# A change to a kernel

A Trainium2 kernel in raw Bass. Each change is traced through the code before it is run; then its result is given, and at the end why.

## The inputs

From the reference program:

~~~python
kernel_name = 'mk_gps_d2_gnn_r8_e6cf32'
~~~

The reference program's inputs, by name, type and shape:

~~~text
x: float32 [1250, 512]
src: int32 [41250]
dst: int32 [41250]
L0_gnn_Ws_self: float32 [3, 512, 512]
L0_gnn_Ws_neigh: float32 [3, 512, 512]
L0_gnn_bs: float32 [3, 512]
L0_mix_Wq: float32 [512, 512]
L0_mix_Wkv: float32 [1024, 512]
L0_ffn_ln_g: float32 [512]
L0_ffn_ln_b: float32 [512]
L0_ffn_Wq: float32 [512, 512]
L0_ffn_Wk: float32 [512, 512]
L0_ffn_Wv: float32 [512, 512]
L0_ffn_Wo: float32 [512, 512]
L0_ffn_qn_g: float32 [64]
L0_ffn_kn_g: float32 [64]
L0_ffn_gate_W: float32 [512, 8]
L0_ffn_gate_b: float32 [8]
L0_ffn_W1: float32 [8, 512, 256]
L0_ffn_b1: float32 [8, 256]
L0_ffn_W2: float32 [8, 256, 512]
L0_ffn_b2: float32 [8, 512]
L1_gnn_weight: float32 [512, 512]
L1_mix_W_in: float32 [512, 512]
L1_mix_b_in: float32 [512]
L1_mix_Wq: float32 [64, 32]
L1_mix_Wk: float32 [64, 32]
L1_mix_Wv: float32 [64, 64]
L1_mix_W_out: float32 [512, 512]
L1_mix_b_out: float32 [512]
L1_ffn_router_w: float32 [512, 8]
L1_ffn_w1: float32 [8, 512, 256]
L1_ffn_b1: float32 [8, 256]
L1_ffn_w2: float32 [8, 256, 512]
L1_ffn_b2: float32 [8, 512]
~~~

## The kernel

This version passes the check below. Parts that the changes do not touch are left out, as marked.

~~~python
from contextlib import ExitStack
import numpy as np
import concourse.bass as bass
from concourse import mybir
F32 = mybir.dt.float32
F32R = mybir.dt.float32r
BF16 = mybir.dt.bfloat16
I32 = mybir.dt.int32
I16 = mybir.dt.int16
ALU = mybir.AluOpType
ACT = mybir.ActivationFunctionType
AX = mybir.AxisListType
N = 1250
D = 512
P = 125
# ... lines 16 to 19 left out
SUB = 3
CHUNKS = SUPERS * SUB
STRIDE = 3
PAD = (STRIDE - 1) * SUB
SPARE = STRIDE * SUB
W = 500
WINDOWS = N * T // W
# ... lines 27 to 32 stand in the diff
            return ctx.enter_context(nc.sbuf_tensor(name, shape, dt))
        self.nc = nc
        self.in_use = []
        self.named = 0
        self.adj = sb("adj", [128, T, N], F32R)
        self.x = sb("x", [128, T, D], F32)
        self.ident = sb("ident", [128, 128], F32)
# ... lines 40 to 42 left out
        self.gain = sb("gain", [128, 16], F32)
# ... lines 44 to 47 left out
        self.ps = ctx.enter_context(nc.psum_tensor("ps", [128, 8, 512], F32))
    def semaphore(self, name):
# ... lines 50 to 59 left out
        def sb(name, shape, dt):
            return ctx.enter_context(nc.sbuf_tensor(name, shape, dt))
# ... lines 62 to 75 left out
def stage_codes(c, m, x, src, dst):
# ... lines 77 to 80 left out
    wbase, low, high, meets = (m.marks[:, k, :] for k in range(4))
    marks = m.marks[:, 4:6, :].rearrange("p a w -> p (a w)")
    ends = m.few[0:2 * WINDOWS, 5:6]
    last, first, rows, before, bases, ones = (m.line[:, k, :] for k in range(6))
    loaded_x, loaded_e, const, iota, step, turned, maxed = map(c.semaphore, (
        "loaded_x", "loaded_e", "const", "iota", "step", "turned", "maxed"))
    LOCAL, CODE = 2 + (T - 1) + 1, 2 + (T - 1) + 2
    MARKS = CODE + 2 + 7
    CHUNKED = MARKS + 6
    with nc.Block() as block:
        @block.sync
# ... lines 92 to 99 stand in the diff
            nc.gpsimd.memset(c.ones[:], 1.0).then_inc(const, 1)
            nc.gpsimd.iota(wbase, [[W, WINDOWS]], base=0, channel_multiplier=0,
                           allow_small_or_imprecise_dtypes=True).then_inc(const, 1)
# ... lines 103 to 105 left out
            nc.gpsimd.affine_select(out=c.ident[:], in_=c.ident[:], compare_op=ALU.not_equal, fill=1.0, base=0,
# ... lines 107 to 113 left out
        def _(v):
# ... lines 115 to 133 left out
            v.wait_ge(turned, 6)
            for k in range(6):
                to = (m.lcol if k < 3 else m.gcol)[:, 0:CHUNKS].rearrange("p (s j) -> p s j", j=SUB)
                link(nc.vector.tensor_copy(to[:, :, k % 3], c.ps[0:P, k, 0:SUPERS]))
            v.wait_ge(turned, 7)
            nc.vector.tensor_reduce(ends, c.ps[0:2 * WINDOWS, 6, 0:SUPERS], AX.X, ALU.max).then_inc(maxed, 1)
            link(nc.vector.memset(ones, 1.0))
            v.wait_ge(turned, 8)
# ... lines 142 to 156 left out
        def _(pe):
            pe.wait_ge(const, 5)
            for k in range(6):
                pe.wait_ge(step, LOCAL if k < 3 else CODE)
                of = (local if k < 3 else code).rearrange("p (j e) -> p j e", j=SUB)
                nc.tensor.transpose(c.ps[0:P, k, 0:SUPERS], of[:, k % 3, :], c.ident[0:SUPERS, 0:SUPERS]).then_inc(turned, 1)
            pe.wait_ge(step, MARKS)
            nc.tensor.transpose(c.ps[0:2 * WINDOWS, 6, 0:SUPERS], marks, c.ident[0:SUPERS, 0:SUPERS]).then_inc(turned, 1)
            pe.wait_ge(maxed, 1)
            nc.tensor.transpose(c.ps[0:1, 7, 0:2 * WINDOWS], ends, c.ident[0:2 * WINDOWS, 0:2 * WINDOWS]).then_inc(turned, 1)
NORMAL_AT = 12
def stage_adjacency(c, m, nat):
    nc = c.nc
    minus_mean, squares, inverse, shift = (c.small[0:P, k:k + T] for k in range(0, 4 * T, T))
    hot, used, window_done, window_free, local_pool, local_act, squared, kept, moments, inverted = map(c.semaphore, (
# ... lines 172 to 174 left out
        made = engine.value_load(m.bounds[0:1, 1, w:w + 1], min_val=0, max_val=(CHUNKS + PAD) * (WINDOWS + 1))
        return (engine.snap(both >> 9).with_bounds(min_val=0, max_val=CHUNKS - SUB), engine.snap(both & 511).with_bounds(min_val=SUB, max_val=CHUNKS + PAD), made)
    with nc.Block() as block:
# ... lines 178 to 184 left out
        def _(v):
            for w in range(WINDOWS):
                first, end, made = bounds(v, w)
                with v.Fori(first, end, STRIDE * SUB) as r:
                    for j in range(STRIDE * SUB):
                        v.wait_ge(used, made + r + (j + 1))
                        nc.vector.tensor_scalar(m.code_hot[:, j, :], m.iota[:], m.gcol[:, bass.ds(r + j, 1)],
                                                float(-W * w), ALU.subtract, ALU.is_equal).then_inc(hot, 1)
                if w == NORMAL_AT:
                    v.wait_ge(moments, 2 * T + 2)
                    nc.vector.reciprocal(inverse, squares).then_inc(inverted, 1)
                    v.wait_ge(inverted, 1)
                    nc.vector.tensor_tensor(shift, minus_mean, inverse, ALU.mult).then_inc(inverted, 1)
# ... lines 198 to 219 left out
        def _(act):
            for i, k in enumerate(range(0, CHUNKS + PAD, 6)):
# ... lines 222 to 224 left out
                nc.scalar.activation(square, m.iota[:, 0:P], ACT.Square, scale=-1.0, bias=m.lcol[:, k:k + 1]).then_inc(squared, 1)
# ... lines 226 to 236 left out
            nc.scalar.activation(squares, squares, ACT.Sqrt, scale=1.0 / D, bias=c.eps[0:P, :]).then_inc(moments, 2)
            for w in range(WINDOWS):
                act.wait_ge(window_done, w + 1)
                if w >= 3:
                    act.wait_ge(kept, 16 * (w - 2))
                nc.scalar.activation(m.counts[:, w % 3],
                                     c.ps[0:P, w % 8, 0:W].rearrange("p (d t) -> p t d", t=T),
                                     ACT.Copy).then_inc(window_free, 1)
# ... lines 245 to 260 left out
        for to, of in loads:
# ... lines 262 to 270 left out
def stage_layernorm(c, nat, to, gains=None, loads=(), twice=False, taken=False):
    nc = c.nc
    of = c.x
# ... lines 274 to 276 left out
    with ExitStack() as s:
        stats_done, moments, shifted, rooted, inverted, loaded, normal, made, copied, low_done, scaled = map(c.semaphore, (
# ... lines 279 to 342 left out
        made, scalar_out, vector_out, scalar_step, vector_step, loaded = map(c.semaphore, (
            "made", "scalar_out", "vector_out", "scalar_step", "vector_step", "loaded"))
# ... lines 345 to 391 left out
def biased_to(to, bias, relu=False):
# ... lines 393 to 397 left out
def turned_product(w, of, rows, copy, kc=KC):
    return [(min(128, rows - 128 * m), n, [(w[:, k, 128 * m:min(rows, 128 * m + 128)], of[:, k, c0:c0 + n]) for k in range(kc)],
             copy(m, slice(c0, c0 + n))) for m in range((rows + 127) // 128) for c0, n in COLS]
def natural_product(of, w, copy, kc=KC):
# ... lines 402 to 406 left out
def stage_degrees(c, nat, loads):
# ... lines 408 to 410 left out
    with ExitStack() as s:
        v_done, p_done, most_done, loaded, made, copied = map(c.semaphore, ("v_done", "p_done", "most_done", "loaded", "made", "copied"))
# ... lines 413 to 456 left out
def stage_l0_mix(c, a, loads):
# ... lines 458 to 473 left out
    def to_v(t):
        def copy(e, ps, link):
            of, to = ps.rearrange("p (a q) -> p a q", a=4), vo[:, t, :, 0:128]
# ... lines 477 to 504 left out
        made, step, quotient, added = map(c.semaphore, ("made", "step", "quotient", "added"))
# ... lines 506 to 536 left out
def stage_elu(c, tiles, tmp):
    nc = c.nc
    with ExitStack() as s:
        made, low, exped, out = map(c.semaphore, ("made", "low", "exped", "out"))
# ... lines 541 to 556 left out
        def _(v):
            for g in range(len(tiles) + 2):
                if g < len(tiles):
                    rows, cols, _, to = tiles[g]
# ... lines 561 to 565 left out
                if g >= 2:
                    rows, cols, _, to = tiles[g - 2]
# ... lines 568 to 570 left out
def counted_sum(nc, ps, counts, parts, flip, exact, before=()):
# ... lines 572 to 575 left out
        ins = nc.tensor.matmul(ps, as_type(l), as_type(r), start=(k == 0), stop=(k == len(pairs) - 1))
# ... lines 577 to 583 left out
def stage_aggregate(c, of_t, to_t, u, b, w, loads, first):
# ... lines 585 to 587 left out
    with ExitStack() as s:
        made, mult, added, out, loaded, degrees = map(c.semaphore, ("made", "mult", "added", "out", "loaded", "degrees"))
# ... lines 590 to 605 left out
        def _(v):
            if first:
                nc.vector.reciprocal(c.inv_t, c.inv_t).then_inc(degrees, 1)
                out_n = c.out_n[0:P, :]
                nc.vector.tensor_reduce(out_n, c.adj[0:P].bitcast(F32), AX.X, ALU.add).then_inc(degrees, 1)
# ... lines 611 to 632 left out
def stage_aggregate_natural(c, of_t, u, b_all, w):
    nc = c.nc
    with ExitStack() as s:
        made, step, out, taken = map(c.semaphore, ("made", "step", "out", "taken"))
# ... lines 637 to 664 left out
def stage_split_product(c, of_t, w, u, scale=None, loads=()):
    nc = c.nc
    with ExitStack() as s:
        made, high, low, scaled, loaded = map(c.semaphore, ("made", "high", "low", "scaled", "loaded"))
# ... lines 669 to 671 left out
        def _(pe):
            for t in range(T):
                if t >= 8:
                    pe.wait_ge(low, t - 7)
# ... lines 676 to 680 left out
        def _(act):
            for t in range(T):
                act.wait_ge(made, t + 1)
                if scale is None:
                    nc.scalar.activation(u[0:P, 0, t, :], c.ps[0:P, t % 8, :], ACT.Copy).then_inc(high, 1)
                else:
                    value = c.scratch[0:P, t % 2, :]
                    if t >= 2:
                        act.wait_ge(low, t - 1)
                    nc.scalar.activation(value, c.ps[0:P, t % 8, :], ACT.Copy, scale=scale[:, t:t + 1]).then_inc(scaled, 1)
                    act.wait_ge(scaled, t + 1)
                    nc.scalar.activation(u[0:P, 0, t, :], value, ACT.Copy).then_inc(high, 1)
        @block.vector
        def _(v):
            for t in range(T):
                v.wait_ge(high, t + 1)
                value = c.ps[0:P, t % 8, :] if scale is None else c.scratch[0:P, t % 2, :]
                nc.vector.tensor_tensor(u[0:P, 1, t, :], value, u[0:P, 0, t, :].bitcast(F32), ALU.subtract).then_inc(low, 1)
def stage_turn_counts(c, rev, staged):
# ... lines 700 to 702 left out
    uses = [(len(tiles) + 3 - k) // 4 for k in range(4)]
    with ExitStack() as s:
        made, scalar_out, vector_out, placed0, placed1, placed2, placed3 = map(c.semaphore, (
            "made", "scalar_out", "vector_out", "placed0", "placed1", "placed2", "placed3"))
        placed = (placed0, placed1, placed2, placed3)
        block = s.enter_context(nc.Block())
        @block.tensor
        def _(pe):
            for g, (i, t0, n) in enumerate(tiles):
                if g >= 8:
                    pe.wait_ge(vector_out if g % 2 else scalar_out, (g - 8) // 2 + 1)
                for k in range(n):
                    ins = nc.tensor.transpose(c.ps[0:P, g % 8, k * P:(k + 1) * P], adj[:, t0 + k, P * i:P * i + P],
                                              c.ident[0:P, 0:P])
                ins.then_inc(made, 1)
        @block.scalar
        def _(act):
            for g in range(0, len(tiles), 2):
# ... lines 721 to 727 stand in the diff
            for g in range(1, len(tiles), 2):
# ... lines 729 to 743 stand in the diff
        made, step, out = map(c.semaphore, ("made", "step", "out"))
        block = s.enter_context(nc.Block())
        @block.tensor
        def _(pe):
            def program(exact):
                for g in range(T):
# ... lines 750 to 752 left out
                    counted_sum(nc, c.ps[0:P, g % 8, :], [rev[:, t, g * P:g * P + P] for t in range(T)],
# ... lines 754 to 774 left out
KEYS = [(0, 512), (512, 512), (1024, N - 1024)]
QUERIES = [(0, 4), (4, 4), (8, 2)]
HEADS = 8
PAIRS = HEADS // 2
TURNS = [(q, i0, ni, j) for q, (i0, ni) in enumerate(QUERIES) for j in range(i0 + ni)]
# ... lines 780 to 801 stand in the diff
SLOTS = len(SLOT)
class Attention:
    def __init__(self, c, outer, ctx):
        def sb(name, shape, dt=F32):
            return ctx.enter_context(c.nc.sbuf_tensor("attention_" + name, shape, dt))
        self.home = outer.enter_context(c.nc.sbuf_tensor("attention_home", [128, PAIRS, T * 128], F32))
        self.one = sb("one", [P, 128], F32R)[:, :]
# ... lines 809 to 816 left out
        self.peaks = c.small[0:P, 440:470].rearrange("p (i b) -> p i b", b=3)
        self.peak = c.small[0:P, 470:480]
        self.tiny = c.small[0:P, 480:481]
        self.sums = c.small[0:P, 112:272].rearrange("p (i h) -> p i h", h=HEADS)
        self.roots = c.small[0:P, 272:432].rearrange("p (i h) -> p i h", h=HEADS)
        self.qgain, self.kgain, self.gain = (c.gain[:, k:k + 1] for k in (8, 9, 10))
    def place_projection(self, nc, ctx):
        def sb(name, shape, dt=F32):
            return ctx.enter_context(nc.sbuf_tensor("attention_" + name, shape, dt))
        self.xt = sb("xt", [128, 2, KC, N], F32R)
        self.raw = sb("raw", [128, KC, D])
        self.w = sb("weights", [128, 2, 2, KC, D], F32R)
        self.passing = sb("passing", [128, 2, D])
# ... lines 830 to 836 stand in the diff
def stage_project(c, m, g, b, gain_loads, weights, kept):
    nc = c.nc
    mv, _ = moments_of(c)
    root, inverse, second = (c.small[0:P, a:a + 10] for a in (80, 90, 100))
    groups = [(t0, n, k) for t0, n in QUERIES for k in range(KC)]
    G = len(groups)
    with ExitStack() as s:
        (loaded_gains, loaded_w, stored, shifted, rooted, inverted, scaled, normal, turned, passed, high, low, consts, gained,
         split_high, split_low, projected, taken, raw_done, summed, head_root, head_inverse) = map(c.semaphore, (
             "loaded_gains", "loaded_w", "stored", "shifted", "rooted", "inverted", "scaled", "normal", "turned", "passed", "high",
# ... lines 847 to 852 left out
        def _(sp):
            for to, of in gain_loads:
                sp.dma_start(to, of).then_inc(loaded_gains, 16)
            for z, w in enumerate(weights):
                if z:
# ... lines 858 to 866 stand in the diff
            nc.gpsimd.memset(m.mask_t, 0.0).then_inc(consts, 1)
            nc.gpsimd.memset(m.tiny, 1e-12).then_inc(consts, 1)
            pool.wait_ge(consts, 3)
# ... lines 870 to 873 left out
            nc.gpsimd.memset(m.peaks, -3e38)
            nc.gpsimd.memset(m.split_v[0:P, :, :, 1, :], 1.0)
            def take_low(z):
                pool.wait_ge(split_high, z + 1)
                nc.gpsimd.tensor_tensor(m.w[:, z % 2, 1], m.raw[:], m.w[:, z % 2, 0].bitcast(F32), ALU.subtract).then_inc(split_low, 1)
# ... lines 879 to 887 left out
        def _(pe):
            for i, (t0, n, k) in enumerate(groups):
                pe.wait_ge(normal, t0 + n)
# ... lines 891 to 895 left out
                ins.then_inc(turned, 1)
            for i in range(3 * T):
# ... lines 898 to 900 left out
                if z == 0:
                    pe.wait_ge(low, KC * (min(t // 4, 2) + 1))
                    pe.wait_ge(passed, min(G + i - 7, G))
                if i >= 8:
                    pe.wait_ge(taken, i - 7)
# ... lines 906 to 909 left out
        def _(act):
            def split_weights(z):
# ... lines 912 to 914 left out
                nc.scalar.activation(m.w[:, z % 2, 0], m.raw[:], ACT.Copy).then_inc(split_high, 1)
# ... lines 916 to 923 left out
            for i, (t0, n, k) in enumerate(groups):
                if i == 4:
                    split_weights(0)
                act.wait_ge(turned, i + 1)
                if i >= 2:
                    act.wait_ge(low, i - 1)
                nc.scalar.activation(m.passing[:, i % 2, 0:n * P], c.ps[:, i % 8, 0:n * P], ACT.Identity, scale=g[:, k:k + 1],
                                     bias=b[:, k:k + 1]).then_inc(passed, 1)
            split_weights(1)
            for i in range(3 * T):
                z, t = divmod(i, T)
                ps = c.ps[0:P, (G + i) % 8, :]
                act.wait_ge(projected, i + 1)
                if z == 0:
                    nc.scalar.activation(m.split_v[0:P, t, :, 0:3:2, :], ps.rearrange("p (a b d) -> p a b d", a=PAIRS, b=2),
# ... lines 939 to 945 stand in the diff
                if i - T >= 2:
                    act.wait_ge(summed, i - T - 1)
                nc.scalar.activation(m.passing[0:P, i % 2, :], ps, ACT.Square).then_inc(taken, 1)
# ... lines 949 to 952 left out
        def _(v):
# ... lines 954 to 965 left out
            for t in range(T):
                nc.vector.tensor_scalar(m.nat[0:P, t, :], c.x[0:P, t, :], mv[:, t, 0:1], inverse[:, t:t + 1],
                                        ALU.subtract, ALU.mult).then_inc(normal, 1)
            v.wait_ge(loaded_gains, 16 * len(gain_loads))
            nc.vector.scalar_tensor_tensor(m.gain, m.kgain, 8.0, m.qgain, ALU.mult, ALU.mult).then_inc(gained, 1)
            for i, (t0, n, k) in enumerate(groups):
                here, cols = m.passing[:, i % 2, 0:n * P], slice(t0 * P, (t0 + n) * P)
                v.wait_ge(passed, i + 1)
                nc.vector.tensor_copy(m.xt[:, 0, k, cols], here).then_inc(high, 1)
                v.wait_ge(high, i + 1)
                nc.vector.tensor_tensor(m.xt[:, 1, k, cols], here, m.xt[:, 0, k, cols].bitcast(F32), ALU.subtract).then_inc(low, 1)
# ... lines 977 to 979 left out
            for i in range(2 * T):
                v.wait_ge(taken, T + i + 1)
                nc.vector.tensor_reduce(m.sums[:, i, :], m.passing[0:P, (T + i) % 2, :].rearrange("p (h d) -> p h d", h=HEADS),
                                        AX.X, ALU.add).then_inc(summed, 1)
                if i:
                    invert(i - 1)
            invert(2 * T - 1)
# ... lines 987 to 995 stand in the diff
            return slice(64 * (h % 2), 64 * (h % 2) + 64)
        def piece(k):
            i, b = PIECES[k]
            c0, n = KEYS[b]
            return i, c0, min(n, P * (i + 1) - c0)
# ... lines 1001 to 1015 stand in the diff
                    pool.wait_ge(rowed, 3 * h)
                nc.gpsimd.tensor_tensor(m.dm[:].rearrange("p (i q) -> p i q", q=P),
                                        c.ident[0:P, 0:P].unsqueeze(1).to_broadcast([P, T, P]),
                                        m.peak.unsqueeze(2).to_broadcast([P, T, P]), ALU.mult).then_inc(diag, 1)
            def divide(h, q):
                pool.wait_ge(inverted, 3 * (h // 2) + q + 1)
                here = m.ot[:, h // 2, columns(q)]
                nc.gpsimd.tensor_tensor(here, here, m.quotients[:, columns(q)], ALU.mult).then_inc(divided, 1)
            again(0)
            diagonal(0)
# ... lines 1026 to 1035 stand in the diff
                    divide(h, 1)
            divide(HEADS - 1, 2)
# ... lines 1038 to 1070 stand in the diff
                ins.then_inc(scored, 1)
            def peaks_row(h, b):
# ... lines 1073 to 1079 stand in the diff
                s0 = max(i0, j) * P
# ... lines 1081 to 1093 stand in the diff
                if j >= i0:
                    ins = nc.tensor.matmul(c.ps[0:P, at % 3, odd:odd + P], m.identb, m.mask_t, start=False, stop=True)
                ins.then_inc(made, 1)
            def weigh(at):
                h, g = divmod(at, STEPS)
# ... lines 1099 to 1101 left out
                pe.wait_ge(exped, at + 1)
                if j == 0 and 3 * h + q >= 2:
                    pe.wait_ge(taken, 2 * (3 * h + q - 1))
                nc.tensor.matmul(c.ps[:, 3 + (3 * h + q) % 2, s0 - i0 * P:s0 - i0 * P + w],
# ... lines 1106 to 1113 stand in the diff
                    for b in range(3):
                        peaks_row(h, b)
            for g in range(STEPS):
                prepare(0, g)
            turned_scores(0)
            turned_scores(1)
            for h in range(HEADS):
                for g in range(STEPS):
                    at = STEPS * h + g
                    if at + 2 < STEPS * HEADS:
                        turned_scores(at + 2)
                    if h + 1 < HEADS:
                        prepare(h + 1, g)
# ... lines 1127 to 1147 stand in the diff
                act.wait_ge(made, at + 1)
                if at >= 4:
                    act.wait_ge(weighed, at - 3)
                nc.scalar.activation(m.probs[:, at % 4, 0:w], c.ps[0:P, at % 3, w % 2:w % 2 + w], ACT.Exp).then_inc(exped, 1)
# ... lines 1152 to 1158 stand in the diff
                ps = c.ps[:, 3 + (3 * h + q) % 2, 0:QUERIES[q][1] * P]
# ... lines 1160 to 1167 stand in the diff
            for g in range(STEPS):
                prepare(0, g)
            exp(0)
            exp(1)
            for h in range(HEADS):
                for g in range(STEPS):
                    at = STEPS * h + g
                    if at + 2 < STEPS * HEADS:
                        exp(at + 2)
                    if h + 1 < HEADS:
# ... lines 1178 to 1180 left out
                            take(h, q)
                    if g == TAKE_AT[2] and h:
                        take(h - 1, 2)
# ... lines 1184 to 1202 stand in the diff
                if h:
                    v.wait_ge(diag, h)
                nc.vector.tensor_reduce(m.peak, m.peaks, AX.X, ALU.max).then_inc(peaked, 1)
            def invert(h, q):
                v.wait_ge(taken, 2 * (3 * h + q + 1))
# ... lines 1208 to 1220 stand in the diff
                prepare(0, g)
            for h in range(HEADS):
                for g in range(STEPS):
                    if h + 1 < HEADS:
# ... lines 1225 to 1231 left out
def stage_gate(c, logits, coef):
# ... lines 1233 to 1235 left out
    with ExitStack() as s:
        step, exped = (c.semaphore(n) for n in ("step", "exped"))
        block = s.enter_context(nc.Block())
        @block.vector
        def _(v):
# ... lines 1241 to 1243 left out
            v.wait_ge(exped, 1)
# ... lines 1245 to 1248 left out
        def _(act):
            act.wait_ge(step, 2)
            nc.scalar.activation(coef, coef, ACT.Exp).then_inc(exped, 1)
CAPACITY = 512
def stage_route(c, logits, coef, work):
# ... lines 1254 to 1256 left out
    expert, left, same, key, one, two, both, slots, keep, spare = (f[:, k] for k in range(10))
# ... lines 1258 to 1261 left out
    with ExitStack() as s:
        consts, step, counted, exped = map(c.semaphore, ("consts", "step", "counted", "exped"))
# ... lines 1264 to 1273 left out
        def _(v):
# ... lines 1275 to 1289 left out
            v.wait_ge(exped, 1)
# ... lines 1291 to 1304 left out
        def _(act):
            act.wait_ge(step, 5 + 3 + 5 + 2)
            nc.scalar.activation(e, d, ACT.Exp).then_inc(exped, 1)
# ... lines 1308 to 1319 left out
    def sb(self, part, shape, dt=F32):
        return self.ctx.enter_context(self.nc.sbuf_tensor(f"{self.name}_{part}", shape, dt))
# ... lines 1322 to 1332 left out
        ins = nc.tensor.matmul(ps, l, r, start=(k == 0), stop=(k == len(pairs) - 1))
    return ins
def stage_experts(c, y, m, w1_d, w2_d):
# ... lines 1336 to 1340 left out
    with ExitStack() as s:
# ... lines 1342 to 1348 left out
        def _(sp):
            with sp.Fori(1, 4) as i:
                for par in range(2):
                    sp.wait_ge(split_low, i * 4 + 2 * (par - 1))
                    for to, of in m.loads(i * 2 + par, par, w1_d, w2_d):
                        sp.dma_start(to, of).then_inc(loaded[par], 16)
        @block.gpsimd
        def _(pool):
            with pool.Fori(0, 4) as i:
                for par in range(2):
                    for k, half in enumerate(halves):
                        pool.wait_ge(split_high, i * 4 + (2 * par + k + 1))
                        nc.gpsimd.tensor_tensor(m.split[:, par, 1, half], m.raw[:, par, half], m.split[:, par, 0, half].bitcast(F32),
                                                ALU.subtract).then_inc(split_low, 1)
# ... lines 1363 to 1431 left out
        made, high_done, low_done, loaded = map(c.semaphore, ("made", "high_done", "low_done", "loaded"))
# ... lines 1433 to 1458 left out
def mixture(c, name, make_y, gate_w, gate_b, b1, w1, b2, w2, route, after=()):
# ... lines 1460 to 1465 left out
            def sb(part, shape, dt=F32):
                return gate.enter_context(nc.sbuf_tensor(f"{name}_{part}", shape, dt))
# ... lines 1468 to 1482 left out
            tiles_on_tensor(c, [(P, 80, ("turn", [lt[:, t * P:t * P + P] for t in range(T)]),
                                 copy_to(logits.rearrange("p t e -> p (t e)")))])
# ... lines 1485 to 1491 left out
def stage_weighted_biases(c, coef, b2, weights_k, biases_k):
    nc = c.nc
    high, low, again = slice(0, 8), slice(64, 72), slice(32, 40)
    with ExitStack() as s:
        zeroed, turned, split, high_done, low_done, made, added = map(c.semaphore, (
# ... lines 1497 to 1540 left out
def stage_split(c, of, to):
    nc = c.nc
    with ExitStack() as s:
        high = c.semaphore("high")
# ... lines 1545 to 1550 left out
def stage_queries_and_values(c, xm, wqv, qn, vn, ke):
# ... lines 1552 to 1554 left out
    with ExitStack() as s:
        made, scalar_out, vector_out, step, exped = map(c.semaphore, ("made", "scalar_out", "vector_out", "step", "exped"))
# ... lines 1557 to 1577 left out
        def _(v):
# ... lines 1579 to 1581 left out
            for g, (t, m) in enumerate(tiles):
                if g % 2 == 0:
                    continue
                if g == 25:
                    v.wait_ge(exped, 2)
# ... lines 1587 to 1592 left out
def stage_keys_and_queries(c, q, ke, kn, vn, kvb):
# ... lines 1594 to 1597 left out
    with ExitStack() as s:
        step, exped, turned, copied, made = map(c.semaphore, ("step", "exped", "turned", "copied", "made"))
        block = s.enter_context(nc.Block())
        @block.tensor
        def _(pe):
            for t in range(T):
                if t >= 6:
                    pe.wait_ge(copied, t - 5)
                for j in range(2):
                    ins = nc.tensor.transpose(c.ps[0:P, t % 6, 128 * j:128 * j + 128], ke[:, j, t * P:t * P + P], c.ident[:, :])
                ins.then_inc(turned, 1)
            for j in range(2):
                for t in range(T):
                    if j == 0:
                        pe.wait_ge(copied, t + 1)
# ... lines 1613 to 1616 left out
        def _(act):
            for t in range(T):
                act.wait_ge(turned, t + 1)
                nc.scalar.activation(kn[:, t, :], c.ps[0:P, t % 6, 0:256], ACT.Copy).then_inc(copied, 1)
            act.wait_ge(step, 2)
            nc.scalar.activation(q, q, ACT.Exp).then_inc(exped, 1)
# ... lines 1623 to 1628 left out
        def _(v):
# ... lines 1630 to 1632 left out
            v.wait_ge(exped, 1)
# ... lines 1634 to 1653 left out
    tiles_on_tensor(c, [(128, n * P, ("turn", [qn[:, t, 128 * g:128 * g + 128] for t in range(t0, t0 + n)]),
                         copy_to(qt[:, g, t0 * P:(t0 + n) * P])) for g in range(2) for t0, n in QUERIES])
# ... lines 1656 to 1672 left out
def layer0_graph(c, a):
    nc = c.nc
    with ExitStack() as ctx:
        def sb(within, name, shape, dt=F32):
            return within.enter_context(nc.sbuf_tensor("graph_" + name, shape, dt))
# ... lines 1678 to 1689 left out
        with ExitStack() as second:
# ... lines 1691 to 1696 left out
            for layer in range(3):
                slot, own_slot = (2 * layer) % 3, (2 * layer + 1) % 3
# ... lines 1699 to 1701 left out
                if later:
                    to = (ha, hb)[layer]
# ... lines 1704 to 1708 left out
def layer0_attention(c, a):
    nc = c.nc
    with ExitStack() as ctx:
        c.recycle()
        kept = nc.dram_tensor("kept_x", (N, D), F32, kind="Internal").ap().rearrange("(t p) d -> p t d", p=P)
        with ExitStack() as inner:
            m = Attention(c, ctx, inner)
            with ExitStack() as first:
# ... lines 1717 to 1722 left out
                stage_project(c, m, g, b, loads, [a["L0_ffn_Wv"], a["L0_ffn_Wk"], a["L0_ffn_Wq"]], kept)
# ... lines 1724 to 1727 left out
            c.recycle()
        def outputs(stack, y, loads):
            w = stack.enter_context(nc.sbuf_tensor("ffn_wo", [128, KC, D], F32))
# ... lines 1731 to 1737 stand in the diff
        def sb(within, name, shape, dt=F32):
            return within.enter_context(nc.sbuf_tensor("layer1_" + name, shape, dt))
        c.recycle()
        c.xt = sb(ctx, "xt", [128, KC, N])
# ... lines 1742 to 1744 left out
        for h in range(2):
            rows = slice(64 * h, 64 * h + 64)
# ... lines 1747 to 1754 left out
        with ExitStack() as second:
            rev = sb(second, "rev", [P, T, N], F32R)
# ... lines 1757 to 1770 left out
def finish(c, out):
    nc = c.nc
    with ExitStack() as s:
        stored = c.semaphore("stored")
        block = s.enter_context(nc.Block())
# ... lines 1776 to 1783 stand in the diff
    from concourse.bass_utils import run_bass_kernel_spmd
    nc = bacc.Bacc("TRN2", target_bir_lowering=False, num_devices=1)
    arrays, aps = {}, {}
    for name, value in inputs.items():
        a = np.ascontiguousarray(value)
        arrays["in_" + name] = a
        aps[name] = nc.dram_tensor("in_" + name, a.shape, mybir.dt.from_np(a.dtype), kind="ExternalInput").ap()
    out = nc.dram_tensor("out", (N, D), F32, kind="ExternalOutput").ap()
    build(nc, aps, out)
    return run_bass_kernel_spmd(nc, [arrays], core_ids=[0]).results[0]["out"]
~~~

## The check

Each version is built for the chip and then run in the instruction-level simulator with its race detector on. The run must end, and the outputs must be finite and agree with the reference within bounds. A version can fail by a data race, a semaphore race, a deadlock, NaN or inf, wrong values, a read of memory that it has not written, or a refusal by the build. The simulator fills memory that was never written with NaN and refuses most reads of bytes that still belong to an earlier tile.

## Change 1, to the kernel above

~~~diff
--- before.py
+++ after.py
@@ -27,6 +27,7 @@
 COLS = [(0, 418), (418, 416), (834, 416)]
 EPS = 1e-5
 EXACT_COUNT = 4000.0
+SPANS = (slice(0, 112), slice(112, P))
 class Chip:
     def __init__(self, nc, ctx):
         def sb(name, shape, dt):
@@ -92,8 +93,9 @@
         def _(sp):
             sp.dma_start(m.ends[:, 0, :], src.rearrange("(s e) -> s e", s=SUPERS)).then_inc(loaded_e, 16)
             sp.dma_start(m.ends[:, 1, :], dst.rearrange("(s e) -> s e", s=SUPERS)).then_inc(loaded_e, 16)
-            sp.dma_start(c.x[0:P], x.rearrange("(t p) d -> p t d", p=P)).then_inc(loaded_x, 16)
-            sp.wait_ge(loaded_x, 16)
+            for rows in SPANS:
+                sp.dma_start(c.x[rows], x.rearrange("(t p) d -> p t d", p=P)[rows]).then_inc(loaded_x, 16)
+            sp.wait_ge(loaded_x, 32)
         @block.gpsimd
         def _(pool):
             nc.gpsimd.memset(c.ident[:], 0.0).then_inc(const, 1)
@@ -721,7 +723,7 @@
                 n = tiles[g][2] * P
                 act.wait_ge(made, g + 1)
                 if g >= 4:
-                    act.wait_ge(placed[g % 4], 16 * (g // 4))
+                    act.wait_ge(placed[g % 4], 32 * (g // 4))
                 nc.scalar.activation(staged[:, g % 4, 0:n], c.ps[0:P, g % 8, 0:n], ACT.Copy).then_inc(scalar_out, 1)
         @block.vector
         def _(v):
@@ -729,15 +731,16 @@
                 n = tiles[g][2] * P
                 v.wait_ge(made, g + 1)
                 if g >= 4:
-                    v.wait_ge(placed[g % 4], 16 * (g // 4))
+                    v.wait_ge(placed[g % 4], 32 * (g // 4))
                 nc.vector.tensor_copy(staged[:, g % 4, 0:n], c.ps[0:P, g % 8, 0:n]).then_inc(vector_out, 1)
         @block.sync
         def _(sp):
             for g, (i, t0, n) in enumerate(tiles):
                 sp.wait_ge(vector_out if g % 2 else scalar_out, g // 2 + 1)
-                sp.dma_start(rev[:, i, t0 * P:(t0 + n) * P].bitcast(F32), staged[:, g % 4, 0:n * P]).then_inc(placed[g % 4], 16)
+                for rows in SPANS:
+                    sp.dma_start(rev[rows, i, t0 * P:(t0 + n) * P].bitcast(F32), staged[rows, g % 4, 0:n * P]).then_inc(placed[g % 4], 16)
             for k in range(4):
-                sp.wait_ge(placed[k], 16 * uses[k])
+                sp.wait_ge(placed[k], 32 * uses[k])
 def stage_graph_product(c, rev, u):
     nc = c.nc
     with ExitStack() as s:
@@ -780,22 +783,24 @@
 STEPS = len(TURNS)
 PIECES = [(i, b) for i in range(T) for b, (c0, _) in enumerate(KEYS) if c0 < P * (i + 1)]
 SIDES = [(z, q) for q in range(len(QUERIES)) for z in range(2)]
-SIDES_AT = {0: (0, 1), 1: (2, 3), 3: (4, 5)}
+SIDES_AT = {0: (0, 1), 2: (2, 3), 4: (4, 5)}
 PIECES_AT = {2: (0, 1), 4: (2, 3), 5: (4, 5), 6: (6, 7), 7: (8, 9), 8: (10, 11), 9: (12, 13), 10: (14, 15), 11: (16, 17)}
+SETS = 3
 PEAK_AT = 11
 ROWS_AT = 18
 TAKE_AT = (5, 13, 1)
 DIVIDE_AT = (7, 15, 3)
 def number_slots():
     slot = {}
-    for g in range(STEPS):
-        for j in SIDES_AT.get(g, ()):
-            slot["side", j] = len(slot)
-        for k in PIECES_AT.get(g, ()):
-            slot["piece", k] = len(slot)
-        if g == ROWS_AT:
-            for b in range(len(COLS)):
-                slot["row", b] = len(slot)
+    for even in (True, False):
+        for g in range(STEPS):
+            for j in SIDES_AT.get(g, ()) if even else ():
+                slot["side", True, j] = len(slot)
+            for k in PIECES_AT.get(g, ()):
+                slot["piece", even, k] = len(slot)
+            if g == ROWS_AT:
+                for b in range(len(COLS)):
+                    slot["row", even, b] = len(slot)
     return slot
 SLOT = number_slots()
 IN_SLOT = list(SLOT)
@@ -830,7 +835,7 @@
     def place_heads(self, nc, ctx):
         def sb(name, shape, dt=F32):
             return ctx.enter_context(nc.sbuf_tensor("attention_" + name, shape, dt))
-        self.ops = sb("ops", [128, 2, 4, N], F32R)
+        self.ops = sb("ops", [128, SETS, 4, N], F32R)
         self.dm = sb("diagonal", [P, N], F32R)
         self.probs = sb("probs", [P, 4, 500])
         self.quotients = sb("quotients", [128, N])
@@ -858,9 +863,10 @@
                     sp.wait_ge(split_low, z)
                 sp.dma_start(m.raw[:], w.rearrange("(k p) n -> p k n", p=128)).then_inc(loaded_w, 16)
                 if z == 0:
-                    sp.dma_start(kept, c.x[0:P]).then_inc(stored, 16)
+                    for span in SPANS:
+                        sp.dma_start(kept[span], c.x[span]).then_inc(stored, 16)
             sp.wait_ge(loaded_w, 48)
-            sp.wait_ge(stored, 16)
+            sp.wait_ge(stored, 32)
         @block.gpsimd
         def _(pool):
             nc.gpsimd.memset(m.mask_n, 0.0).then_inc(consts, 1)
@@ -939,7 +945,7 @@
                                          ACT.Copy).then_inc(taken, 1)
                     if t == T - 1:
                         split_weights(2)
-                        act.wait_ge(stored, 16)
+                        act.wait_ge(stored, 32)
                         act.wait_ge(low, G)
                     continue
                 nc.scalar.activation(natural(z, t), ps.rearrange("p (a e) -> p a e", a=PAIRS), ACT.Copy).then_inc(raw_done, 1)
@@ -987,9 +993,9 @@
 def stage_heads(c, m):
     nc = c.nc
     with ExitStack() as s:
-        (minus, turned, high, low, copied, scored, maxed, peaked, diag, rowed, levelled, made, exped, weighed, taken, inverted,
+        (minus, turned, high, low, copied, doubled, scored, maxed, peaked, diag, rowed, levelled, made, exped, weighed, taken, inverted,
          divided) = map(c.semaphore, (
-             "minus", "turned", "high", "low", "copied", "scored", "maxed", "peaked", "diag", "rowed", "levelled", "made", "exped",
+             "minus", "turned", "high", "low", "copied", "doubled", "scored", "maxed", "peaked", "diag", "rowed", "levelled", "made", "exped",
              "weighed", "taken", "inverted", "divided"))
         block = s.enter_context(nc.Block())
         def rows(h):
@@ -1001,15 +1007,21 @@
         def columns(q):
             t0, n = QUERIES[q]
             return slice(t0 * P, (t0 + n) * P)
-        def bank(kind, k):
-            return 5 + SLOT[kind, k] % 3
+        def bank(kind, h, k):
+            return 5 + SLOT[kind, h % 2 == 0, k] % 3
         def last_step(q):
             return sum(a + n for a, n in QUERIES[0:q + 1])
         @block.gpsimd
         def _(pool):
-            def again(h):
-                pool.wait_ge(high, 6 * h + 5)
-                nc.gpsimd.tensor_copy(m.ops[0:64, h % 2, 2, :], m.ops[0:64, h % 2, 0, :].bitcast(F32)).then_inc(copied, 1)
+            def again(p):
+                for h in (2 * p, 2 * p + 1):
+                    o = m.ops[:, h % SETS]
+                    pool.wait_ge(high, 12 * p + 9 + h % 2)
+                    nc.gpsimd.tensor_copy(o[0:64, 2, :], o[0:64, 0, :].bitcast(F32)).then_inc(copied, 1)
+                for h in (2 * p, 2 * p + 1):
+                    o = m.ops[:, h % SETS]
+                    pool.wait_ge(high, 12 * p + 11 + h % 2)
+                    nc.gpsimd.tensor_copy(o[64:128, 1, :], o[0:64, 1, :].bitcast(F32)).then_inc(doubled, 1)
             def diagonal(h):
                 pool.wait_ge(peaked, h + 1)
                 if h:
@@ -1026,10 +1038,10 @@
             for h in range(HEADS):
                 if h and h % 2 == 0:
                     divide(h - 1, 2)
-                if h + 1 < HEADS:
-                    again(h + 1)
                 if h % 2:
                     divide(h, 0)
+                    if h + 1 < HEADS:
+                        again(h // 2 + 1)
                 if h + 1 < HEADS:
                     diagonal(h + 1)
                 if h % 2:
@@ -1038,33 +1050,36 @@
         @block.tensor
         def _(pe):
             def wait_for_slot(h, kind, k):
-                before = SLOTS * h + SLOT[kind, k] - 3
+                before = SLOTS * (h // 2) + SLOT[kind, h % 2 == 0, k] - 3
                 if before < 0:
                     return
-                h, (kind, k) = before // SLOTS, IN_SLOT[before % SLOTS]
+                p, (kind, even, k) = before // SLOTS, IN_SLOT[before % SLOTS]
+                h = 2 * p + (0 if even else 1)
                 if kind == "side":
-                    pe.wait_ge(low, 6 * h + k + 1)
+                    pe.wait_ge(low, 12 * p + 2 * k + 2)
                 elif kind == "piece":
                     pe.wait_ge(maxed, len(PIECES) * h + k + 1)
                 else:
                     pe.wait_ge(levelled, 3 * h + k + 1)
-            def turn(h, j):
+            def turn(p, j):
                 z, q = SIDES[j]
                 t0, n = QUERIES[q]
-                wait_for_slot(h, "side", j)
+                wait_for_slot(2 * p, "side", j)
                 for i in range(n):
-                    of = (m.q[:, h // 2, t0 + i, :] if z == 0 else m.k[:, t0 + i, 128 * (h // 2):128 * (h // 2) + 128])
-                    ins = nc.tensor.transpose(c.ps[:, bank("side", j), i * P:(i + 1) * P], of, c.ident[0:P, 0:P])
+                    of = m.q[:, p, t0 + i, :] if z == 0 else m.k[:, t0 + i, 128 * p:128 * p + 128]
+                    ins = nc.tensor.transpose(c.ps[:, bank("side", 0, j), i * P:(i + 1) * P], of, c.ident[0:P, 0:P])
                 ins.then_inc(turned, 1)
             def score(h, k):
                 i, c0, w = piece(k)
                 wait_for_slot(h, "piece", k)
-                pe.wait_ge(low, 6 * h + 2 * (min(i // 4, 2) + 1))
+                if h % 2 == 0 and k == 0:
+                    pe.wait_ge(doubled, h + 2)
+                pe.wait_ge(low, 12 * (h // 2) + 4 * (min(i // 4, 2) + 1))
                 d0, d1 = max(P * i, c0), min(P * (i + 1), c0 + w)
                 even = w + w % 2
-                at = bank("piece", k)
-                ins = nc.tensor.matmul(c.ps[0:P, at, 0:even], m.ops[:, h % 2, 0, P * i:P * i + P],
-                                       m.ops[:, h % 2, 1, c0:c0 + even], start=True, stop=(d1 <= d0))
+                at = bank("piece", h, k)
+                ins = nc.tensor.matmul(c.ps[0:P, at, 0:even], m.ops[:, h % SETS, 0, P * i:P * i + P],
+                                       m.ops[:, h % SETS, 1, c0:c0 + even], start=True, stop=(d1 <= d0))
                 if d1 > d0:
                     ins = nc.tensor.matmul(c.ps[0:P, at, d0 - c0:d1 - c0], m.identb, m.mask_n[:, d0 - P * i:d1 - P * i],
                                            start=False, stop=True)
@@ -1073,7 +1088,7 @@
                 c0, n = COLS[b]
                 wait_for_slot(h, "row", b)
                 pe.wait_ge(diag, h + 1)
-                nc.tensor.matmul(c.ps[:, bank("row", b), 0:n], m.one, m.dm[:, c0:c0 + n], start=True, stop=True).then_inc(rowed, 1)
+                nc.tensor.matmul(c.ps[:, bank("row", h, b), 0:n], m.one, m.dm[:, c0:c0 + n], start=True, stop=True).then_inc(rowed, 1)
             def turned_scores(at):
                 h, g = divmod(at, STEPS)
                 q, i0, ni, j = TURNS[g]
@@ -1081,13 +1096,13 @@
                 w = (i0 + ni) * P - s0
                 odd = w % 2
                 if g == 0:
-                    pe.wait_ge(low, 6 * h + 6)
+                    pe.wait_ge(low, 12 * (h // 2) + 12)
                     pe.wait_ge(copied, h + 1)
                     pe.wait_ge(levelled, 3 * h + 3)
-                    pe.wait_ge(minus, 2)
+                    pe.wait_ge(minus, SETS)
                 if at >= 3:
                     pe.wait_ge(exped, at - 2)
-                o = m.ops[:, h % 2]
+                o = m.ops[:, h % SETS]
                 out = c.ps[0:P, at % 3, 0:w + odd]
                 nc.tensor.matmul(out, o[:, 1, j * P:j * P + P], o[:, 0, s0 - odd:s0 + w], start=True, stop=False)
                 ins = nc.tensor.matmul(out, o[0:65, 3, j * P:j * P + P], o[0:65, 2, s0 - odd:s0 + w], start=False, stop=(j < i0))
@@ -1106,8 +1121,8 @@
                                  m.v[0:P, j, 192 * (h // 2) + 64 * (h % 2):192 * (h // 2) + 64 * (h % 2) + 128],
                                  m.probs[:, at % 4, 0:w], start=(j == 0), stop=(j == i0 + ni - 1)).then_inc(weighed, 1)
             def prepare(h, g):
-                for j in SIDES_AT.get(g, ()):
-                    turn(h, j)
+                for j in SIDES_AT.get(g, ()) if h % 2 == 0 else ():
+                    turn(h // 2, j)
                 for k in PIECES_AT.get(g, ()):
                     score(h, k)
                 if g == ROWS_AT:
@@ -1127,21 +1142,21 @@
                     weigh(at)
         @block.scalar
         def _(act):
-            def take_high(h, j):
+            def take_high(p, j):
                 z, q = SIDES[j]
-                act.wait_ge(turned, 6 * h + j + 1)
-                if h >= 2 and j == 0:
-                    act.wait_ge(made, STEPS * (h - 1))
-                o, ps = m.ops[:, h % 2], c.ps[rows(h), bank("side", j), 0:QUERIES[q][1] * P]
-                if z == 0:
-                    nc.scalar.activation(o[0:64, 0, columns(q)], ps, ACT.Copy).then_inc(high, 1)
-                else:
-                    nc.scalar.activation(o[64:128, 1, columns(q)], ps, ACT.Copy, scale=m.gain[rows(h)])
-                    nc.scalar.activation(o[0:64, 1, columns(q)], ps, ACT.Copy, scale=m.gain[rows(h)]).then_inc(high, 1)
+                act.wait_ge(turned, 6 * p + j + 1)
+                if p and j == 0:
+                    act.wait_ge(made, STEPS * (2 * p - 1))
+                for h in (2 * p, 2 * p + 1):
+                    to, ps = m.ops[0:64, h % SETS, z, columns(q)], c.ps[rows(h), bank("side", 0, j), 0:QUERIES[q][1] * P]
+                    if z == 0:
+                        nc.scalar.activation(to, ps, ACT.Copy).then_inc(high, 1)
+                    else:
+                        nc.scalar.activation(to, ps, ACT.Copy, scale=m.gain[rows(h)]).then_inc(high, 1)
             def level(h, b):
                 c0, n = COLS[b]
                 act.wait_ge(rowed, 3 * h + b + 1)
-                nc.scalar.activation(m.ops[64:65, h % 2, 2, c0:c0 + n], c.ps[64:65, bank("row", b), 0:n], ACT.Copy).then_inc(levelled, 1)
+                nc.scalar.activation(m.ops[64:65, h % SETS, 2, c0:c0 + n], c.ps[64:65, bank("row", h, b), 0:n], ACT.Copy).then_inc(levelled, 1)
             def exp(at):
                 q, i0, ni, j = TURNS[at % STEPS]
                 w = (i0 + ni) * P - max(i0, j) * P
@@ -1152,7 +1167,7 @@
             def take(h, q):
                 act.wait_ge(weighed, STEPS * h + last_step(q))
                 if h % 2 == 0 and q == 0:
-                    act.wait_ge(turned, 6 * min(h + 2, HEADS))
+                    act.wait_ge(turned, 6 * (h // 2 + 1))
                 if h >= 2:
                     act.wait_ge(divided, 3 * (h // 2 - 1) + q + 1)
                 mine, ones = rows(h), rows(h + 1)
@@ -1160,8 +1175,8 @@
                 nc.scalar.activation(m.quotients[mine, columns(q)], ps[ones], ACT.Copy).then_inc(taken, 1)
                 nc.scalar.activation(m.ot[mine, h // 2, columns(q)], ps[mine], ACT.Copy).then_inc(taken, 1)
             def prepare(h, g):
-                for j in SIDES_AT.get(g, ()):
-                    take_high(h, j)
+                for j in SIDES_AT.get(g, ()) if h % 2 == 0 else ():
+                    take_high(h // 2, j)
                 if g == ROWS_AT:
                     for b in range(3):
                         level(h, b)
@@ -1184,19 +1199,21 @@
             take(HEADS - 1, 2)
         @block.vector
         def _(v):
-            def take_low(h, j):
+            def take_low(p, j):
                 z, q = SIDES[j]
-                v.wait_ge(high, 6 * h + j + 1)
-                o, ps = m.ops[:, h % 2], c.ps[rows(h), bank("side", j), 0:QUERIES[q][1] * P]
-                if z == 0:
-                    nc.vector.tensor_tensor(o[64:128, 0, columns(q)], ps, o[0:64, 0, columns(q)].bitcast(F32), ALU.subtract).then_inc(low, 1)
-                else:
-                    nc.vector.scalar_tensor_tensor(o[0:64, 3, columns(q)], ps, m.gain[rows(h)], o[0:64, 1, columns(q)].bitcast(F32),
-                                                   ALU.mult, ALU.subtract).then_inc(low, 1)
+                for h in (2 * p, 2 * p + 1):
+                    o, ps = m.ops[:, h % SETS], c.ps[rows(h), bank("side", 0, j), 0:QUERIES[q][1] * P]
+                    v.wait_ge(high, 12 * p + 2 * j + h % 2 + 1)
+                    if z == 0:
+                        nc.vector.tensor_tensor(o[64:128, 0, columns(q)], ps, o[0:64, 0, columns(q)].bitcast(F32),
+                                                ALU.subtract).then_inc(low, 1)
+                    else:
+                        nc.vector.scalar_tensor_tensor(o[0:64, 3, columns(q)], ps, m.gain[rows(h)], o[0:64, 1, columns(q)].bitcast(F32),
+                                                       ALU.mult, ALU.subtract).then_inc(low, 1)
             def reduce(h, k):
                 i, c0, w = piece(k)
                 v.wait_ge(scored, len(PIECES) * h + k + 1)
-                nc.vector.tensor_reduce(m.peaks[:, i, PIECES[k][1]:PIECES[k][1] + 1], c.ps[0:P, bank("piece", k), 0:w], AX.X,
+                nc.vector.tensor_reduce(m.peaks[:, i, PIECES[k][1]:PIECES[k][1] + 1], c.ps[0:P, bank("piece", h, k), 0:w], AX.X,
                                         ALU.max).then_inc(maxed, 1)
             def peak(h):
                 v.wait_ge(maxed, len(PIECES) * (h + 1))
@@ -1208,13 +1225,13 @@
                 here = m.quotients[:, columns(q)]
                 nc.vector.reciprocal(here, here).then_inc(inverted, 1)
             def prepare(h, g):
-                for j in SIDES_AT.get(g, ()):
-                    take_low(h, j)
+                for j in SIDES_AT.get(g, ()) if h % 2 == 0 else ():
+                    take_low(h // 2, j)
                 for k in PIECES_AT.get(g, ()):
                     reduce(h, k)
                 if g == PEAK_AT:
                     peak(h)
-            for par in range(2):
+            for par in range(SETS):
                 nc.vector.tensor_scalar(m.ops[64:65, par, 3, :], c.ones[64:65, 0:1].to_broadcast([1, N]), -1.0, None,
                                         ALU.mult).then_inc(minus, 1)
             for g in range(STEPS):
@@ -1731,7 +1748,7 @@
             tiles_on_tensor(c, [], [(w[:], a["L0_ffn_Wo"].rearrange("(k p) n -> p k n", p=128))])
             split_tiles_on_tensor(c, product_split(c, w, m.ot, y), loads)
         mixture(c, "mix0", outputs, a["L0_ffn_gate_W"], a["L0_ffn_gate_b"],
-                a["L0_ffn_b1"], a["L0_ffn_W1"], a["L0_ffn_b2"], a["L0_ffn_W2"], False, [(c.x[0:P], kept)])
+                a["L0_ffn_b1"], a["L0_ffn_W1"], a["L0_ffn_b2"], a["L0_ffn_W2"], False, [(c.x[rows], kept[rows]) for rows in SPANS])
 def layer1(c, a):
     nc = c.nc
     with ExitStack() as ctx:
@@ -1776,8 +1793,8 @@
         @block.sync
         def _(sp):
             rows = out.rearrange("(t p) d -> p t d", p=P)
-            sp.dma_start(rows[0:112], c.x[0:112]).then_inc(stored, 16)
-            sp.dma_start(rows[112:P], c.x[112:P]).then_inc(stored, 16)
+            for span in SPANS:
+                sp.dma_start(rows[span], c.x[span]).then_inc(stored, 16)
             sp.wait_ge(stored, 32)
 def kernel(**inputs):
     import concourse.bacc as bacc
~~~

### Trace

1. Hunks in order.
- `SPANS` is added: partitions 0:112 and 112:125.
- `stage_codes`: the load of `c.x` becomes two DMAs; `loaded_x` is awaited at 32.
- `stage_turn_counts`: each placement becomes two DMAs; waits on `placed` go from 16 to 32 per use.
- Constants: `SIDES_AT` keys 0, 2, 4; `SETS = 3`; slots are numbered over a pair of heads (even, then odd).
- `place_heads`: `ops` goes from 2 to 3 sets.
- `stage_project`: the store to `kept` is split; `stored` is awaited at 32.
- `stage_heads`: new semaphore `doubled`; `bank` takes a head; `again`, `turn`, `take_high` and `take_low` work per pair; `score` gains a wait; `ops` is indexed by `h % SETS`; `minus` reaches 3.
- `mixture` call: two loads of `c.x`. `finish`: the same two stores as a loop.

2. The split DMAs. `c.x[rows]` for 0:112 and 112:125 covers 125 partitions with no overlap. Two increments of 16 make 32, and `sp.wait_ge(loaded_x, 32)` needs both complete. The semaphore is only awaited at the full total, so a mixture of partial counts cannot satisfy it. The Trainium skill's DMA page says that two DMAs sharing a semaphore can fool an intermediate wait; no intermediate value is awaited here. `stored` at 32 closes the same way, both on sync and on scalar.

3. `placed`. Can a later use of a slot meet a wait meant for an earlier one? For g = 4, the writer waits `placed[0]` ≥ 32·1, which is both halves of g = 0. The next pair on that semaphore is issued only after `scalar_out` ≥ 3, the increment of g = 4's own staging copy, and that copy follows the wait. For g = 8 the wait is 64. At the end, `32 * uses[k]` matches two DMAs per use. The count closes.

4. The `mixture` loads. The list now has two entries instead of one; the lines that consume `after` are left out, so whether they count by `len` is not shown. No finding rests on it.

5. Slots and banks. T = N/P = 10, and `QUERIES` gives 4 + 8 + 10 = 22 steps. `PIECES` has 4 + 8 + 6 = 18 entries, and `PIECES_AT` places all 18. Even head: sides 0,1 take slots 0,1; sides 2,3 take 2,3; pieces 0,1 take 4,5; sides 4,5 take 6,7; pieces 2..17 take 8..23; rows take 24..26. Odd head: pieces 27..44, rows 45..47. `SLOTS` = 48, a multiple of 3, so the bank rotation 5, 6, 7 continues across pairs. `wait_for_slot` looks 3 slots back: side 3 (slot 3) waits on side 0, `low` ≥ 2. `take_low` makes two increments per side, so after side k the count is 12p + 2k + 2, as awaited. Rows and pieces use `3*h+k+1` and `18*h+k+1` with h rebuilt from `even`. This closes.

6. Do scalar and vector collide in a side bank? After head 2p's activation, vector reads `ps` rows 0:64 while scalar may read rows 64:128 for head 2p+1. These are different quadrants of one bank, and the Trainium skill's PSUM page measures such pairs as clean. On the same rows, `v.wait_ge(high, 12 * p + 2 * j + h % 2 + 1)` orders vector behind scalar.

7. Reuse of `ops`. Pair p writes sets 2p%3 and (2p+1)%3. For p = 1 these are sets 2 and 0; set 0 belonged to head 0, while head 1 is live in set 1. `act.wait_ge(made, STEPS * (2 * p - 1))` = 22 means all of head 0's turned scores are complete, and scalar and vector writes follow through `high`. For p = 2, sets 1 and 2: last users are head 1 and head 2, and `made` ≥ 66 covers heads 0..2. The head in flight then is 3, in set 0. This closes.

8. New operand on gpsimd: `tensor_copy(o[64:128, 1, :], o[0:64, 1, :].bitcast(F32))`. Both sides are SBUF, starting at 0 and 64. It fills the upper half that scalar used to write; the consumer is the `score` matmul, which contracts all 128 partitions. Its source is complete when `high` reaches 12p + 11 for the even head and 12p + 12 for the odd one: side 5 is (z = 1, q = 2), and it makes increments 11 and 12. The whole row of N columns is copied, so all three query groups of z = 1 must exist first.

9. Which side steps feed that copy, and where does PE first need it? The added line is `if h % 2 == 0 and k == 0: pe.wait_ge(doubled, h + 2)`. For head 0 this is `doubled` ≥ 2, needed at piece 0, which `PIECES_AT` puts at g = 2. PE runs `prepare(0, 0)`: `turn(0,0)`, `turn(0,1)`. `prepare(0, 1)` is empty. `prepare(0, 2)`: `turn(0,2)`, which has slot 2 and no slot wait; `turn(0,3)`, waiting `low` ≥ 2; then `score(0, 0)`.

10. Values at that moment. `score(0, 0)` first waits for its slot: slot 4 − 3 = 1, side 1, `low` ≥ 4, which is reachable. Then it waits `doubled` ≥ 2. PE has issued four turns, so `turned` stops at 4. `take_high(0, 4)` waits `turned` ≥ 5, so scalar stops with `high` = 4 · 2 = 8. Pool is in `again(0)`, whose first wait is `high` ≥ 12·0 + 9 = 9. It never gets past it, so the `doubled` copies, which need 11 and 12, are not reached.

11. Can anything else release it? `turn(0,4)` and `turn(0,5)` are at `SIDES_AT` key 4, hence in `prepare(0, 4)`, later in PE's own program than `score(0, 0)`. The semaphore wait holds the in-order PE stream. Within a `prepare`, sides do come before pieces, but only sides of the same g. `high` is incremented only in `take_high`, each time behind `turned`; `doubled` is incremented only in `again`. Vector has finished `take_low` for sides 0..3 (`low` = 8) and blocks on `scored` in `reduce(0, 0)`. The cycle is PE → `doubled` → pool → `high` 9 → scalar → `turned` 5 → PE. No schedule avoids it, as it is in the first preparation of head 0.

12. Remaining places. The old code had no such cycle: scalar itself wrote the upper half of row 1, per side, and `score` waited, besides its slot, only for the `low` count of its query group. `turned_scores` waits `low` ≥ 12·(h//2) + 12, `copied` ≥ h + 1 and `minus` ≥ 3; these totals are consistent with `range(SETS)` and with `again`'s two `copied` per pair. `take` waits `turned` ≥ 6·(h//2 + 1), all of that pair's turns, before the first output of the pair. `ops` grows by 4·1250·4 = 20000 bytes per partition; the other tensors of the stage are partly left out, so a total cannot be formed.

13. Weighing. The DMA splits, slot numbering and three-set rotation hold. The fault is certain: piece 0 of head 0 at g = 2 waits for a copy that depends on sides 4 and 5, turned on the same PE queue at g = 4. The forecast is that the run stops in `stage_heads` with PE, scalar, vector and pool all waiting. The lesser risk is a refusal for space, which the printed lines cannot establish.

Verdict before the run: it deadlocks (chance of passing: 3 in 100).

### Result

The version deadlocked.

~~~text
DeadlockException: Deadlock detected!
simulate(): machine quiescent with 34 timeline(s) still parked — deadlock:
  core 0 I-11724: parked on SemWait { wait: SyncWait { sync_type: semaphore, id: 102, ant_name: Some("high_121"), wait_mode: sem_ge_imm, wait_value: Some(9), wait_reg: None }, receive_overhead_ns: 35 }
  core 0 I-11823: parked on SemWait { wait: SyncWait { sync_type: semaphore, id: 105, ant_name: Some("doubled_124"), wait_mode: sem_ge_imm, wait_value: Some(2), wait_reg: None }, receive_overhead_ns: 12 }
  core 0 I-13535: parked on SemWait { wait: SyncWait { sync_type: semaphore, id: 101, ant_name: Some("turned_120"), wait_mode: sem_ge_imm, wait_value: Some(5), wait_reg: None }, receive_overhead_ns: 8 }
[cut]
~~~

## Trying a fix

Steps 9 to 11 name this cycle: `doubled_124` at 2 holds PE, `high_121` at 9 Pool, `turned_120` at 5 scalar; the rest is cut. Sides 4 and 5 must precede piece 0. Likewise `again(1)` must precede `divide(1, 0)`, whose head-1 weighing follows `score(2, 0)` on PE.

~~~diff
--- before.py
+++ after.py
@@ -784,5 +784,5 @@
 PIECES = [(i, b) for i in range(T) for b, (c0, _) in enumerate(KEYS) if c0 < P * (i + 1)]
 SIDES = [(z, q) for q in range(len(QUERIES)) for z in range(2)]
-SIDES_AT = {0: (0, 1), 2: (2, 3), 4: (4, 5)}
+SIDES_AT = {0: (0, 1), 1: (2, 3), 2: (4, 5)}
 PIECES_AT = {2: (0, 1), 4: (2, 3), 5: (4, 5), 6: (6, 7), 7: (8, 9), 8: (10, 11), 9: (12, 13), 10: (14, 15), 11: (16, 17)}
 SETS = 3
@@ -1040,7 +1040,7 @@
                     divide(h - 1, 2)
                 if h % 2:
-                    divide(h, 0)
                     if h + 1 < HEADS:
                         again(h // 2 + 1)
+                    divide(h, 0)
                 if h + 1 < HEADS:
                     diagonal(h + 1)
~~~

All six turns now precede `score` on PE, so `high` reaches 12 and Pool can raise `doubled` to 2. For later pairs Pool copies before waiting for `inverted`. Sides take slots 0 to 5 and even pieces 6 to 23; `SLOTS` stays 48, and the waits follow the table. Space is unchanged, and the failing version already reached simulation. The remaining risk is a race or a wrong value that the deadlock hid, including in left-out lines. Chance of passing: 85 in 100.

The patched version passed the check.

The run confirms that the cycle is cured; it was not run on a chip. "Sides 4 and 5 must precede piece 0" holds only for a whole-row copy: copied per query group, piece 0 needs sides 0 and 1. The patch gives up interleaving sides 4 and 5 with the first pieces. The swap of `again` and `divide` was not tested alone, and the calls of `invert` are left out.

## Why change 1 failed

The rule comes from the code: an increment that can only follow a blocked wait cannot release it, on any schedule. Before the change, scalar wrote the upper half of row 1 itself for each side with z = 1, and `score` waited, besides its slot, only for its query group's `low`. A chip would hang too: the hang page of the Trainium skill names an unsatisfiable set of semaphore waits as a cause.

The trace in hindsight. The forecast was right, and steps 9 to 11 decided it. Step 8 named only `score` as the consumer of the copied half; `turned_scores` reads row 1 on all 128 partitions too, and is covered because `score` waits for `doubled` earlier on the same queue. The trace did not notice `divide(h, 0)` ahead of `again(h // 2 + 1)` in the pool loop, which likely makes a second cycle; no run showed it. With `divide(1, 0)` first, Pool would likely need `take(1, 0)` and so `weighed` 22 + 4 = 26, while PE would have issued only 24 before `score(2, 0)`. Step 4 left the consumer of `after` open; the patched version passed with the two loads. Step 12 left the space total open; the failing build reached the simulator, so a refusal for space is excluded.

To carry over. When a per-slice write is moved to another engine as one whole-row copy, check that nothing the copy needs, directly or through other engines, stands behind the wait for that copy in the waiting engine's own program order. Check also what the copying engine waits for before that copy.
